# A change to a kernel

A Trainium2 kernel in Tile for eight cores. Each change is traced through the code before it is run; then its result is given, and at the end why.

## The inputs

From the reference program:

~~~python
kernel_name = 'mk_adj_preln_d1_adj_r2_7eca2c'
_drawn_inputs = setup_float32
def setup_float32(seed: int=0):
    np.random.seed(seed)
    _w = jnp.asarray
    def _rec_inputs():
        import jax
        import jax.numpy as jnp
        _gk = jax.random.key(0)
        x = -0.0002928 + 1 * jax.random.normal(jax.random.fold_in(_gk, 1), (8, 1024, 256), jnp.float32)
        _a = jax.random.bernoulli(jax.random.fold_in(_gk, 2), 0.00390625, (1024, 1024))
        _af = _a.astype(jnp.float32)
        adj = _af
        return (x, adj)
    x, adj = _rec_inputs()
    def _L0_gnn_setup():
        import jax, jax.numpy as jnp
        import numpy as np
        B, N, D, H = (4, 1024, 256, 8)
        HD = D // H
        key = jax.random.key(0)
        ks = jax.random.split(key, 10)
        x = jax.random.normal(ks[0], (B, N, D), dtype=jnp.float32)
        adj = (jax.random.uniform(ks[1], (N, N)) < 0.1).astype(jnp.float32)
        s = 1.0 / np.sqrt(D)
        Wq = jax.random.normal(ks[2], (D, D), dtype=jnp.float32) * s
        Wk = jax.random.normal(ks[3], (D, D), dtype=jnp.float32) * s
        Wv = jax.random.normal(ks[4], (D, D), dtype=jnp.float32) * s
        Wo = jax.random.normal(ks[5], (D, D), dtype=jnp.float32) * s
        bq = jnp.zeros((D,), jnp.float32)
        bk = jnp.zeros((D,), jnp.float32)
        bv = jnp.zeros((D,), jnp.float32)
        bo = jnp.zeros((D,), jnp.float32)
        return {'x': x, 'adj': adj, 'Wq': Wq, 'bq': bq, 'Wk': Wk, 'bk': bk, 'Wv': Wv, 'bv': bv, 'Wo': Wo, 'bo': bo}
    _L0_gnn_all = _L0_gnn_setup()
    _L0_gnn_in = {k: v for k, v in _L0_gnn_all.items() if k in ('Wq', 'bq', 'Wk', 'bk', 'Wv', 'bv', 'Wo', 'bo')}
    del _L0_gnn_all
    return {'x': x, 'adj': adj, 'L0_gnn_Wq': _L0_gnn_in['Wq'], 'L0_gnn_bq': _L0_gnn_in['bq'], 'L0_gnn_Wk': _L0_gnn_in['Wk'], 'L0_gnn_bk': _L0_gnn_in['bk'], 'L0_gnn_Wv': _L0_gnn_in['Wv'], 'L0_gnn_bv': _L0_gnn_in['bv'], 'L0_gnn_Wo': _L0_gnn_in['Wo'], 'L0_gnn_bo': _L0_gnn_in['bo']}
def setup_float32(seed=0):
    import zlib
    import numpy as np
    out = dict(_drawn_inputs(seed))
    spreads = {'L0_gnn_bq': (0.0, 0.664),
     'L0_gnn_bk': (0.0, 0.8),
     'L0_gnn_bv': (0.0, 0.1),
     'L0_gnn_bo': (0.0, 0.1)}
    factors = {}
    for name, (base, spread) in spreads.items():
        noise = np.random.default_rng([zlib.crc32(name.encode()), seed]).standard_normal(out[name].shape)
        drawn = base * np.exp(spread * noise) if base else spread * noise
        out[name] = jnp.asarray(drawn.astype(out[name].dtype))
    for name, factor in factors.items():
        out[name] = (out[name] * factor).astype(out[name].dtype)
    return out
def setup_inputs():
    return {k: jnp.asarray(v).astype(jnp.bfloat16) for k, v in setup_float32(0).items()}
~~~

## The kernel

This version passes the check below. Parts that the changes do not touch are left out, as marked.

~~~python
import math
import concourse.bass as bass
import concourse.tile as tile
from concourse import mybir
BF = mybir.dt.bfloat16
F32 = mybir.dt.float32
ACT = mybir.ActivationFunctionType
ALU = mybir.AluOpType
AX = mybir.AxisListType
N, D, H, HD = 1024, 256, 8, 32
NT = 8
EPS = 1e-5
SCALE = 1.0 / math.sqrt(HD)
CHUNKS = [(0, 2), (2, 2), (4, 2), (6, 1), (7, 1)]
VW = HD + 1
GROUPS = [(0,), (1,), (2,), (3,), (4,)]
EBUFS = 8
HORD = (0, 2, 1, 3)
ATS = [(0, 2), (2, 8)]
FLAG = 1
UZ = 18
QUIET = 24000
BIAS = 1500
SPLIT = 4
COLD = 5500
T0 = 6600
SAFE = 30.0
def input_shard_spec():
    cores = ("core_a", "core_b", "hbm")
    return {"x": (cores, None, None), "adj": (None, cores)}
def kernel(tc, ins, outs):
    nc = tc.nc
    out = outs[0]
    with tc.sbuf_pool(name="const", bufs=1) as cp:
        oki, kept = fast(tc, ins, out, cp)
        ok = nc.values_load(oki[:], min_val=0, max_val=1)
        with tc.If(ok == 0):
            fallback(tc, out, *kept)
class Task:
    def __init__(self, eng, dur, prio, fn, deps, ring=None, frees=None, fixed=None, flex=False, after=0, late=False):
        self.eng, self.dur, self.prio, self.fn, self.deps = eng, dur, prio, fn, deps
        self.ring, self.frees, self.fixed, self.flex, self.after = ring, frees, fixed, flex, after
        self.late = late
        self.end = None
def plan():
    steps = []
    for ci, (t0, nt) in enumerate(CHUNKS):
        kts = range(0, NT, 4 // nt)
        if ci == 0:
            steps += [(ci, t0, nt, hg, kt0) for kt0 in kts for hg in range(2)]
        else:
            steps += [(ci, t0, nt, hg, kt0) for hg in range(2) for kt0 in kts]
    ufirst = [2 * next(k for k, s in enumerate(steps) if s[0] == c) for c in range(len(CHUNKS))]
    return ufirst, 2 * len(steps), steps, None
def order(tasks):
    free = {"pe": 400, "act": 2300, "dve": 2200, "pool": 6800, "dma": 0, "sp": 8000}
    rings, ring_end, frees_left = [], {}, {}
    for t in tasks:
        if t.frees is not None:
            frees_left[t.frees] = frees_left.get(t.frees, 0) + 1
    todo, out, last_pe = list(tasks), [], 400
    def ready(t, eng):
        r = t.fixed if t.fixed is not None else 0
        for d in t.deps:
            if d.end is None:
                return None
            same = d.eng == eng
            r = max(r, d.end + (0 if d.eng == "dma" or eng == "act" == d.eng else 60 if same else 220 if d.eng == "pe" else 160) + t.after)
        if t.ring is not None and t.ring not in rings and len(rings) >= 2:
            old = rings[-2]
            if frees_left[old]:
                return None
            r = max(r, ring_end[old] + 160)
        return r
    while todo:
        best = None
        for t in todo:
            opts = [(t.eng, t.dur if not isinstance(t.dur, tuple) else t.dur[0])]
            if isinstance(t.eng, tuple):
                opts = list(zip(t.eng, t.dur))
            cand = None
            for eng, dur in opts:
                r = ready(t, eng)
                if r is None:
                    break
                s = max(r, free[eng])
                wait = s + dur + (BIAS if eng == "dve" and len(opts) > 1 else 0)
                if cand is None or wait < cand[3]:
                    cand = (s, eng, dur, wait)
            if cand and (best is None or (cand[0], t.prio) < (best[0], best[3].prio)):
                best = (*cand[:3], t)
        s, eng, dur, t = best
        if eng == "pe":
            n = int((s - free["pe"] - 100) // (210 if free["pe"] < COLD or t.late else 110))
            if n > 0:
                out.append((free["pe"], "gap", min(n, 40 if s < QUIET else 2)))
        t.eng = eng
        t.end = s + dur
        if eng != "dma":
            free[eng] = t.end
        if t.ring is not None and t.ring not in rings:
            rings.append(t.ring)
        if t.frees is not None:
            frees_left[t.frees] -= 1
            ring_end[t.frees] = max(ring_end.get(t.frees, 0), t.end)
        out.append((s, "task", t))
        todo.remove(t)
    out.sort(key=lambda e: e[0])
    return [(k, t) for _, k, t in out]
def fast(tc, ins, out, cp):
# ... lines 111 to 122 left out
    ):
        xs = cp.tile([128, NT, D], BF, name="xs")
        xv = x[0].rearrange("(t p) d -> p t d", p=128)
        W = {}
        for nm in ("Wq", "Wk", "Wv", "Wo"):
            W[nm] = cp.tile([128, 2, D], BF, name=nm)
        def loadw(eng, nm):
            eng.dma_start(out=W[nm][:], in_=ins["L0_gnn_" + nm].rearrange("(c p) e -> p c e", p=128))
        adjs = cp.tile([128, NT, 128], BF, name="adjs")
        av_ = adj.rearrange("(t p) k -> p t k", p=128)
        bqk = cp.tile([128, 3, 2], BF, name="bqk")
        bo = cp.tile([128, D], BF, name="bo")
        def loadb(eng, j, nm):
            eng.dma_start(out=bqk[:, j, :], in_=ins["L0_gnn_" + nm].rearrange("(c p) -> p c", p=128))
# ... lines 137 to 151 left out
        ident = cp.tile([128, 128], BF, name="ident")
        onesf = cp.tile([128, 128], BF, name="onesf")
        onesn = cp.tile([128, 128], BF, name="onesn")
# ... lines 155 to 159 left out
        KZ = cp.tile([128, 4, N], BF, name="KZ")
        zeros = cp.tile([128, 256], BF, name="zeros")
        nc.vector.memset(zeros[:], 0.0)
        nc.vector.memset(KZ[:, 0:2], 0.0)
        epst = cp.tile([128, 1], F32, name="epst")
        nc.gpsimd.memset(epst[:], EPS)
        expo = cp.tile([128, 4], F32, name="expo")
        nc.gpsimd.memset(expo[:], -0.5)
        bqk32 = cp.tile([128, 3, 2], F32, name="bqk32")
        V = cp.tile([128, NT, H, VW], BF, name="V")
        nc.gpsimd.memset(V[:, :, :, HD : HD + 1], 1.0)
        nc.gpsimd.memset(onesn[:], 1.0 / N)
        hsum = cp.tile([128, 2, 32], BF, name="hsum")
# ... lines 173 to 177 left out
        hT = cp.tile([128, 2, N], BF, name="hT")
        QT = cp.tile([128, 2, N], BF, name="QT")
        KT = cp.tile([128, 2, N], BF, name="KT")
        st = cp.tile([128, NT, 6], F32, name="st")
        mv = cp.tile([128, NT, 2], F32, name="mv")
        rstd = cp.tile([128, NT], F32, name="rstd")
        hn = cp.tile([128, NT, D], BF, name="hn")
        atm = [cp.tile([128, (b - a) * 128], BF, name=f"atm{a}") for a, b in ATS]
        ats = [cp.tile([128, NT, (b - a) * 128], BF, name=f"at{a}") for a, b in ATS]
        opened = {}
        lone = cp.tile([128, NT], F32, name="lone")
        diag = cp.tile([128, NT, 128], BF, name="diag")
        Vm = cp.tile([128, H * VW], BF, name="Vm")
        spare = [psA.tile([128, 512], F32, name="acc0")]
        tasks = []
        V_, S_, G_, T_ = "dve", "act", "pool", "pe"
        def add(eng, dur, prio, fn, deps=(), **kw):
            t = Task(eng, dur, prio, fn, [d for d in deps if d is not None], **kw)
            tasks.append(t)
            return t
        def due(u):
            return T0 + 920 * u
        def got(ns):
            return add("dma", 0, 0, None, fixed=ns)
        def busy(n):
            for _ in range(n):
                first = not begun
                begun.add(0)
                nc.tensor.matmul(
                    spare[0][:, 272:512], lhsT=zeros[:, 0:128], rhs=zeros[:, 0:240],
                    start=first, stop=False, skip_group_check=True,
                )
        begun = set()
        tens = {}
# ... lines 212 to 216 left out
        def bias32():
            nc.scalar.copy(bqk32[:, 0:2], bqk[:, 0:2])
        t_bias = add(S_, 100, due(0) - 1200, bias32, [b_in])
        t_stats, t_rstd, t_norm, t_h = {}, {}, {}, {}
        for p in range(4):
            base = due(4 * p) - 9500
            def stats(t):
                nc.vector.bn_stats(st[:, t, :], xs[:, t, :])
            def aggr(t):
                nc.vector.bn_aggr(mv[:, t, :], st[:, t, :])
            def rstd_(p):
                sl = slice(2 * p, 2 * p + 2)
                nc.scalar.activation(rstd[:, sl], mv[:, sl, 1], ACT.Ln, bias=epst[:])
                nc.scalar.activation(rstd[:, sl], rstd[:, sl], ACT.Exp, scale=-0.5)
            def rstd_pool(p):
                sl = slice(2 * p, 2 * p + 2)
                nc.gpsimd.tensor_scalar(rstd[:, sl], mv[:, sl, 1], EPS, None, ALU.add)
                nc.gpsimd.tensor_tensor(rstd[:, sl], rstd[:, sl], expo[:, 0:2], ALU.pow)
            def norm(t):
                nc.vector.tensor_scalar(
                    hn[:, t, :], xs[:, t, :], mv[:, t, 0:1], rstd[:, t : t + 1], ALU.subtract, ALU.mult
                )
            def flip(p, t):
                if t == 2 * p:
                    tens["pt", p] = psX.tile([128, 2, 256], BF, name="pt", tag="x")
                for kc in range(2):
                    nc.tensor.transpose(
                        tens["pt", p][:, kc, (t % 2) * 128 : (t % 2) * 128 + 128],
                        hn[:, t, kc * 128 : kc * 128 + 128], ident[:],
                    )
            def relu(p):
                nc.vector.tensor_scalar_max(hT[:, :, p * 256 : p * 256 + 256], tens.pop(("pt", p))[:], 0.0)
# ... lines 249 to 263 left out
        def proj_mm(key, p, nm, hg):
            if key not in tens:
                tens[key] = psX.tile([128, 2, 256], F32, name="ps_p", tag="x")
            for kc in range(2):
                nc.tensor.matmul(
                    tens[key][:, (nm, hg) != key[2], :], lhsT=W[nm][:, kc, hg * 128 : hg * 128 + 128],
                    rhs=hT[:, kc, p * 256 : p * 256 + 256], start=kc == 0, stop=kc == 1,
                )
        def proj_out(key, p, nm, hg, eng):
            dst, b = (QT, 0) if nm == "Wq" else (KT, 1)
            src = tens[key][:, (nm, hg) != key[2], :]
            cs = slice(p * 256, p * 256 + 256)
            if eng == V_:
                nc.vector.tensor_scalar_add(dst[:, hg, cs], src, bqk32[:, b, hg : hg + 1])
            else:
                nc.scalar.activation(dst[:, hg, cs], src, ACT.Identity, bias=bqk32[:, b, hg : hg + 1])
        def proj_both(key, p, nm):
            dst, b = (QT, 0) if nm == "Wq" else (KT, 1)
            nc.vector.tensor_tensor(
                dst[:, :, p * 256 : p * 256 + 256], tens[key][:],
                bqk32[:, b].unsqueeze(2).to_broadcast([128, 2, 256]), ALU.add,
            )
        def project(p, what, need, engs):
            key = ("proj", p, what[0])
            mms = [
# ... lines 289 to 304 left out
        ufirst, U, steps, hold = plan()
        for ci, p in ((1, 1), (2, 2), (3, 3)):
            project(p, (("Wq", 0), ("Wq", 1)), (due(ufirst[ci]) - 10000, due(ufirst[ci]) - 10000), None)
        def spread(hg, i):
            r = slice(32 * i, 32 * i + 32)
            nc.sync.dma_start(out=KZ[r, hg * 2 + i % 2, :], in_=KT[r, hg, :])
        t_z = {}
        for hg in range(2):
# ... lines 313 to 315 left out
        def projv_mm(p, j):
            if j == 0:
                tens["v", p] = psX.tile([128, 2, D], F32, name="ps_v", tag="x")
            t = 2 * p + j
            for kc in range(2):
                nc.tensor.matmul(
                    tens["v", p][:, j, :], lhsT=hT[:, kc, t * 128 : t * 128 + 128], rhs=W["Wv"][:, kc, :],
                    start=kc == 0, stop=kc == 1,
                )
        def projv_out(p):
            o = V[:, 2 * p : 2 * p + 2, :, 0:HD].rearrange("p t h d -> p (t h) d")
            nc.vector.tensor_copy(o, tens.pop(("v", p))[:].rearrange("p t (h d) -> p (t h) d", d=HD))
        for p in range(4):
            mm = [
                add(T_, 230, due(4 * p + 6), lambda p=p, j=j: projv_mm(p, j), [t_h[p], wv_in], ring=("v", p))
                for j in range(2)
            ]
            t_v[p] = add(V_, 600, due(4 * p + 7), lambda p=p: projv_out(p), mm, frees=("v", p))
        t_at, t_diag = {}, {}
        def adj_mm(j):
            t0, t1 = ATS[j]
            tens["at", j] = pa = psX.tile([128, t1 - t0, 128], BF, name="pa", tag="x")
            for t in range(t0, t1):
                nc.tensor.transpose(pa[:, t - t0, :], adjs[:, t, :], ident[:])
        def adj_out(j):
            nc.vector.tensor_copy(atm[j][:], tens.pop(("at", j))[:].rearrange("p t q -> p (t q)"))
        def adj_enter(j):
            block = tc.collective(
                replica_groups=[list(range(8))], shared_outs=[ats[j][:]], sems=1, stream=f"adj{j}"
            )
            opened["adj", j] = block, block.__enter__()
        def adj_share(j):
            block, cc = opened.pop(("adj", j))
            inc = cc.remote_dma_broadcast_einops(
                ats[j][:], atm[j][:], remote_sem=cc.sems[0], repeat="R p f -> S p R f"
            )
            cc.wait_inc(cc.sems[0], inc, acquire=[ats[j][:]])
            block.__exit__(None, None, None)
        def at_ap(k0, k1, t0, t1):
            j = int(t0 >= ATS[1][0])
            return ats[j][:, k0:k1, (t0 - ATS[j][0]) * 128 : (t1 - ATS[j][0]) * 128]
        def degree_mm(t0, nt):
            tens["deg", t0] = ps = psX.tile([128, nt], F32, name="ps_deg", tag="x")
            for j in range(nt):
                for kt in range(NT):
                    nc.tensor.matmul(
                        ps[:, j : j + 1], lhsT=at_ap(kt, kt + 1, t0 + j, t0 + j + 1)[:, 0, :], rhs=onesf[:, 0:1],
                        start=kt == 0, stop=kt == NT - 1,
                    )
        def degree_out(t0, nt):
            nc.vector.tensor_single_scalar(lone[:, t0 : t0 + nt], tens.pop(("deg", t0))[:], 0.0, ALU.is_equal)
        def degree_diag(t):
            nc.gpsimd.tensor_tensor(
                diag[:, t, :], ident[:], lone[:, t : t + 1].to_broadcast([128, 128]), ALU.mult
            )
        t_send = None
        for j, (t0, t1) in enumerate(ATS):
            en = add(G_, 300, -9000 + j, lambda j=j: adj_enter(j), [t_send])
            mm = add(T_, 70 * (t1 - t0), due(7 * j) - 4000, lambda j=j: adj_mm(j), [adj_in[j], ident_in], ring=("at", j))
            o = add(V_, 66 + 67 * (t1 - t0), due(7 * j) - 4000, lambda j=j: adj_out(j), [mm], frees=("at", j))
            t_send = add(G_, 300, due(7 * j) - 4000, lambda j=j: adj_share(j), [o, en])
            there = add("dma", 2900 if j == 0 else 6000, 0, None, [t_send])
            for t in range(t0, t1):
                t_at[t] = there
        for ci, (t0, nt) in enumerate(CHUNKS):
            need = due(ufirst[ci] + 9) if ci < 2 else due(ufirst[ci] - 5)
            mm = add(T_, 260 * nt, need, lambda t0=t0, nt=nt: degree_mm(t0, nt),
                     [t_at[t0]], ring=("deg", t0))
            o = add(V_, 75, need, lambda t0=t0, nt=nt: degree_out(t0, nt), [mm], frees=("deg", t0))
            for t in range(t0, t0 + nt):
                t_diag[t] = add(G_, 400, need, lambda t=t: degree_diag(t), [o])
        def mean_mm(part):
            if part == 0:
                tens["mean"] = psX.tile([128, H * VW], F32, name="ps_m", tag="x")
            for t in range(2 * part, 2 * part + 2):
                nc.tensor.matmul(
                    tens["mean"][:], lhsT=onesn[:], rhs=V[:, t].rearrange("p h d -> p (h d)"),
                    start=t == 0, stop=t == NT - 1,
                )
        mm = [
            add(T_, 240, due(18), lambda part=part: mean_mm(part), [t_v[p] for p in range(4)], ring="mean")
            for part in range(4)
        ]
        t_mean = add(V_, 340, due(19), lambda: nc.vector.tensor_copy(Vm[:], tens.pop("mean")[:]), mm, frees="mean")
        cb = cp.tile([128, D], F32, name="cb")
        bvb = cp.tile([128, 2, 128], BF, name="bvb")
        bo_in = got(8200)
        def bvb_():
            for c in range(2):
                nc.vector.tensor_scalar_mul(bvb[:, c, :], onesf[:], bqk32[:, 2, c : c + 1])
        def cb_mm():
            tens["cb"] = psX.tile([128, D], F32, name="psc", tag="x")
            for c in range(2):
                nc.tensor.matmul(tens["cb"][:], lhsT=bvb[:, c, :], rhs=W["Wo"][:, c, :], start=c == 0, stop=c == 1)
        t1 = add(G_, 130, due(20), lambda: nc.gpsimd.tensor_copy(bqk32[:, 2], bqk[:, 2]), [bo_in])
        t1 = add(V_, 300, due(21), bvb_, [t1])
        t1 = add(T_, 230, due(21), cb_mm, [t1, wo_in], ring="cb")
        t_cb = add(V_, 335, due(22), lambda: nc.vector.tensor_tensor(cb[:], tens.pop("cb")[:], bo[:], ALU.add), [t1],
                   frees="cb")
        sqr = cp.tile([128, 2, 2, N], BF, name="sqr")
        nrm = cp.tile([128, 1], BF, name="nrm")
        nrow = cp.tile([1, 2, 32], F32, name="nrow")
        bnd = cp.tile([1, 32], F32, name="bnd")
        okm = cp.tile([1, 1], F32, name="okm")
        okall = cp.tile([1, 8], F32, name="okall")
        okf = cp.tile([1, 1], F32, name="okf")
        oki = cp.tile([1, 1], mybir.dt.int32, name="oki")
        def guard_sq(i, hg, half):
            src = (QT, KT)[i]
            sl = slice(half * 512, half * 512 + 512)
            nc.gpsimd.tensor_tensor(sqr[:, i, hg, sl], src[:, hg, sl], src[:, hg, sl], ALU.mult)
        def guard_mm(j):
            i, half = divmod(j, 2)
            if j == 0:
                tens["g"] = psX.tile([128, 512], F32, name="ps_g", tag="x")
            for hg in range(2):
                nc.tensor.matmul(
                    tens["g"][32 * j : 32 * j + 32, :], lhsT=hsum[:, hg, :],
                    rhs=sqr[:, i, hg, half * 512 : half * 512 + 512], start=hg == 0, stop=hg == 1,
                    tile_position=(0, 32 * j), skip_group_check=True,
                )
        def guard_max():
            nc.vector.reduce_max(nrm[:], tens.pop("g")[:], axis=AX.X)
        def guard_row():
            tens["gb"] = ps = psX.tile([1, 128], F32, name="ps_b", tag="x")
            nc.tensor.matmul(ps[:], lhsT=nrm[:], rhs=ident[:], start=True, stop=True)
        def guard_bound():
            row = tens.pop("gb")[:].rearrange("o (i f h) -> o i h f", i=2, f=2)
            nc.vector.reduce_max(nrow[:], row, axis=AX.X)
            nc.vector.tensor_tensor(bnd[:], nrow[:, 0], nrow[:, 1], ALU.mult)
            nc.vector.reduce_max(okm[:], bnd[:], axis=AX.X)
        def guard_flag():
            nc.vector.tensor_single_scalar(okall[:], okall[:], (SAFE / SCALE) ** 2, ALU.is_le)
            nc.vector.tensor_reduce(okf[:], okall[:], axis=AX.X, op=ALU.min)
            nc.vector.tensor_copy(oki[:], okf[:])
        gm = []
        for i in (1, 0):
            for half in range(2):
                src = t_k if i == 1 else t_q
                gm += [
                    add(G_, 1107, due(26 if i == 1 else 36), lambda i=i, hg=hg, half=half: guard_sq(i, hg, half),
                        [src[p, hg] for p in (2 * half, 2 * half + 1)])
                    for hg in range(2)
                ]
        mm = [add(T_, 450, due(42), lambda j=j: guard_mm(j), gm, ring="g") for j in range(4)]
        t1 = add(V_, 600, due(42), guard_max, mm, frees="g")
        t1 = add(T_, 60, due(42), guard_row, [t1], ring="gb")
        t_ok = add(V_, 240, due(42), guard_bound, [t1], frees="gb")
        accs, Es = {(0, 0): spare[0]}, {}
        fresh = {(0, 0)}
        def scores(u):
            k, hp = divmod(u, 2)
            ci, t0, nt, hg, kt0 = steps[k]
            ktn, nq = 4 // nt, nt * 128
            qs = slice(t0 * 128, t0 * 128 + nq)
            tens["S", u] = S = psS.tile([128, 2, ktn, nq], F32, name="S", tag="s")
            for kj in range(ktn):
                for j in range(2):
                    kt = kt0 + kj
                    ks = slice(kt * 128, kt * 128 + 128)
                    if u >= UZ:
                        r, w, lhsT = 64 * j, 64, KZ[64 * j : 64 * j + 64, hg * 2 + hp, ks]
                    else:
                        r = 32 * HORD[hp * 2 + j]
                        w, lhsT = 32, KT[r : r + 32, hg, ks]
                    nc.tensor.matmul(
                        S[:, j, kj, :], lhsT=lhsT, rhs=QT[r : r + w, hg, qs], start=True, stop=True,
                        tile_position=(r, 0),
                    )
        def expo_(u):
            k, hp = divmod(u, 2)
            ci, t0, nt, hg, kt0 = steps[k]
            if hp == 0:
                Es[k] = ep.tile([128, 4, 4 // nt, nt * 128], BF, name="E")
            nc.scalar.activation(Es[k][:, 2 * hp : 2 * hp + 2], tens.pop(("S", u))[:], ACT.Exp, scale=SCALE)
        def masked(u, a, b, eng):
            k = u // 2
            ci, t0, nt, hg, kt0 = steps[k]
            ktn, nq = 4 // nt, nt * 128
            E = Es[k]
            am = at_ap(kt0, kt0 + ktn, t0, t0 + nt)
            if eng == G_:
                nc.gpsimd.tensor_tensor(E[:, a], E[:, a], am, ALU.mult)
            else:
                nc.vector.tensor_tensor(
                    E[:, a:b], E[:, a:b], am.unsqueeze(1).to_broadcast([128, b - a, ktn, nq]), ALU.mult
                )
        def attend(u):
            k, hp = divmod(u, 2)
            ci, t0, nt, hg, kt0 = steps[k]
            new = (ci, hg) not in accs
            if (ci, hg) in fresh:
                fresh.remove((ci, hg))
                new = True
            elif new:
                accs[ci, hg] = psA.tile([128, 512], F32, name=f"acc{hg}")
            acc = spare[0] = accs[ci, hg]
            for i in (2 * hp + 1, 2 * hp):
                for kj in range(4 // nt):
                    for q in range(nt):
                        o = q * 4 * VW + HORD[i] * VW
                        nc.tensor.matmul(
                            acc[:, o : o + VW], lhsT=Es[k][:, i, kj, q * 128 : q * 128 + 128],
                            rhs=V[:, kt0 + kj, hg * 4 + HORD[i], :], start=new, stop=False, skip_group_check=True,
                        )
                        new = False
        t_exp, t_att, t_fill = {}, {}, {}
        t_on = {}
        for u in range(U):
            k, hp = divmod(u, 2)
            ci, t0, nt, hg, kt0 = steps[k]
            kps = sorted({(kt0 + j) // 2 for j in range(4 // nt)})
            qps = sorted({(t0 + j) // 2 for j in range(nt)})
            deps = [t_k[p, hg] for p in kps] if u < UZ else [t_z[hg, HORD[2 * hp]], t_z[hg, HORD[2 * hp + 1]]]
            deps += [t_q[p, hg] for p in qps]
            if u >= 2:
                deps.append(t_exp[u - 2])
            t_fill[u] = add(T_, 390, due(u) - 9000, lambda u=u: scores(u), deps)
            deps = [t_fill[u]] + ([t_exp[u - 1]] if u else [])
            if hp == 0 and k >= EBUFS:
                deps += [t_att[2 * (k - EBUFS)], t_att[2 * (k - EBUFS) + 1]]
            t_exp[u] = add(S_, 904, due(u), lambda u=u: expo_(u), deps)
            amd = [t_at[t0]]
            late = 2500 if u < U - 8 else -4000 if u < U - 4 else -16000
            if hp == 0:
                ms = [
                    add((V_, G_) if u < U - 6 else V_, (335, 1107), due(u + 1) + late,
                        lambda e=V_, u=u: masked(u, 0, 1, e), [t_exp[u]] + amd, flex=True),
                    add(V_, 335, due(u + 1) + late, lambda u=u: masked(u, 1, 2, V_), [t_exp[u]] + amd),
                ]
            elif u % SPLIT == 1 and u < U - 6:
                ms = [
                    add((V_, G_), (335, 1107), due(u + 1) + late,
                        lambda e=V_, u=u: masked(u, 2, 3, e), [t_exp[u]] + amd, flex=True),
                    add(V_, 335, due(u + 1) + late, lambda u=u: masked(u, 3, 4, V_), [t_exp[u]] + amd),
                ]
            else:
                ms = [add(V_, 602, due(u + 1) + late, lambda u=u: masked(u, 2, 4, V_), [t_exp[u]] + amd)]
            vs = [t_v[p] for p in kps]
            t_att[u] = add(T_, 200, due(u + 2) + late + abs(late), lambda u=u: attend(u), ms + vs, late=u >= U - 3)
            t_att[u].acc = (ci, hg)
        def f1_mm(ci, hg):
            t0, nt = CHUNKS[ci]
            for q in range(nt):
                nc.tensor.matmul(
                    accs[ci, hg][:, q * 4 * VW : (q + 1) * 4 * VW], lhsT=diag[:, t0 + q, :],
                    rhs=Vm[:, hg * 4 * VW : (hg + 1) * 4 * VW], start=False, stop=True, skip_group_check=True,
                )
        def a4(ci, hg):
            nt = CHUNKS[ci][1]
            return accs[ci, hg][:, 0 : nt * 4 * VW].rearrange("p (q h d) -> p q h d", q=nt, d=VW)
        def f1_rec(ci, hg):
            rec = tens["rec", ci, hg] = wp.tile([128, CHUNKS[ci][1], 4], F32, name="rec")
            nc.vector.reciprocal(rec[:], a4(ci, hg)[:, :, :, HD])
        def f1_on(ci, hg):
            nt = CHUNKS[ci][1]
            on = tens["on", ci, hg] = wp.tile([128, nt, 4, HD], BF, name=f"on{hg}")
            nc.vector.tensor_tensor(
                on[:], a4(ci, hg)[:, :, :, 0:HD],
                tens.pop(("rec", ci, hg))[:].unsqueeze(3).to_broadcast([128, nt, 4, HD]), ALU.mult,
            )
        def f2_mm(ci, hg):
            nt = CHUNKS[ci][1]
            on = tens.pop(("on", ci, hg))
            pt = tens["ptO", ci, hg] = psX.tile([128, nt * 128], BF, name="ptO", tag="x")
            for q in range(nt):
                nc.tensor.transpose(
                    pt[:, q * 128 : q * 128 + 128], on[:, q].rearrange("p h d -> p (h d)"), ident[:]
                )
        def f2_out(ci, hg):
            oT = tens["oT", ci, hg] = wp.tile([128, CHUNKS[ci][1] * 128], BF, name=f"oT{hg}")
            nc.vector.tensor_copy(oT[:], tens.pop(("ptO", ci, hg))[:])
        group_of = {ci: g for g, cs in enumerate(GROUPS) for ci in cs}
        mines = {}
        def f3_mm(ci, q):
            tens["po", ci, q] = po = psX.tile([128, D], F32, name="po", tag="x")
            for hg in range(2):
                nc.tensor.matmul(
                    po[:], lhsT=tens["oT", ci, hg][:, q * 128 : q * 128 + 128], rhs=W["Wo"][:, hg, :],
                    start=hg == 0, stop=False,
                )
            nc.tensor.matmul(po[:], lhsT=ident[:], rhs=xs[:, CHUNKS[ci][0] + q, :], start=False, stop=True)
        def f3_out(ci, q):
            t = CHUNKS[ci][0] + q
            g = group_of[ci]
            g0 = CHUNKS[GROUPS[g][0]][0]
            nc.vector.tensor_tensor(mines[g][:, t - g0, :], tens.pop(("po", ci, q))[:], cb[:], ALU.add)
        def enter(g):
            every = cp.tile([128, 8, mines[g].shape[1], D], BF, name=f"every{g}")
            flag = [okall[:]] if g == FLAG else []
            block = tc.collective(replica_groups=[list(range(8))], shared_outs=[every[:]] + flag, sems=1, stream=g)
            opened[g] = block, block.__enter__(), every, flag
        def share(g):
            g0 = CHUNKS[GROUPS[g][0]][0]
            block, cc, every, flag = opened.pop(g)
            inc = cc.remote_dma_broadcast_einops(
                every[:], mines[g][:], remote_sem=cc.sems[0], repeat="R p t d -> S p R t d"
            )
            if flag:
                inc += cc.remote_dma_broadcast_einops(
                    okall[:], okm[:], remote_sem=cc.sems[0], repeat="R p f -> S p (R f)"
                )
            cc.wait_inc(cc.sems[0], inc, acquire=[every[:]] + flag)
            block.__exit__(None, None, None)
            gn = mines[g].shape[1]
            ov = out.rearrange("r (t p) d -> p r t d", p=128)
            for t in range(gn):
                nc.sync.dma_start(out=ov[:, :, g0 + t, :], in_=every[:, :, t, :])
        ready = {}
        before = None
        for ci, (t0, nt) in enumerate(CHUNKS):
            g = group_of[ci]
            if g not in mines:
                mines[g] = cp.tile([128, sum(CHUNKS[c][1] for c in GROUPS[g]), D], BF, name=f"mine{g}")
            last = ufirst[ci] + 16 // (2 // nt) - 1
            need = due(last + 4) - 12000
            t_o = []
            for hg in range(2):
                mine_att = [t for t in t_att.values() if t.acc == (ci, hg)]
                m = add(T_, 60 * nt + 50, need, lambda ci=ci, hg=hg: f1_mm(ci, hg),
                        mine_att + [t_mean] + [t_diag[t] for t in range(t0, t0 + nt)], late=ci == len(CHUNKS) - 1)
                r = add(V_, 110 * nt, need, lambda ci=ci, hg=hg: f1_rec(ci, hg), [m])
                on = add(V_, 170 * nt, need, lambda ci=ci, hg=hg: f1_on(ci, hg), [r])
                t_on[ci, hg] = on
                f = add(T_, 60 * nt + 50, need, lambda ci=ci, hg=hg: f2_mm(ci, hg), [on, ident_in], ring=("ptO", ci, hg),
                        late=ci == len(CHUNKS) - 1)
                t_o.append(add(V_, 70 + 130 * nt, need, lambda ci=ci, hg=hg: f2_out(ci, hg), [f],
                               frees=("ptO", ci, hg)))
            outs_ = []
            for q in range(nt):
                m = add(T_, 340, need, lambda ci=ci, q=q: f3_mm(ci, q), t_o + [wo_in], ring=("po", ci, q),
                        late=ci == len(CHUNKS) - 1)
                outs_.append(add(V_, 335, need, lambda ci=ci, q=q: f3_out(ci, q), [m, t_cb],
                                 frees=("po", ci, q)))
            ready.setdefault(g, []).extend(outs_)
            if ci == GROUPS[g][-1]:
                en = add(G_, 400, need - 5000, lambda g=g: enter(g), [t_att[last - 4], before])
                sh = add(G_, 600, need, lambda g=g: share(g), [en] + ready[g] + ([t_ok] if g == FLAG else []),
                         after=(3000, 3000, 1500, 800, 0)[g])
                before = sh
                if g == FLAG:
                    add(V_, 230, due(U - 6), guard_flag, [sh], after=9000)
        for t in t_att.values():
            ci, hg = t.acc
            if ci and (ci - 1, hg) in t_on:
                t.deps.append(t_on[ci - 1, hg])
        gap_at = 0
        busy(1)
        for kind, t in order(tasks):
            if kind == "gap":
                busy(t)
            elif t.fn:
                if t.flex:
                    t.fn(t.eng)
                else:
                    t.fn()
    return oki, (ats, QT, KT, V, xs, cb, W["Wo"], ident)
def fallback(tc, out, ats, QT, KT, V, xs, cb, Wo, ident):
    nc = tc.nc
# ... lines 675 to 679 left out
    ):
        mine = fp.tile([128, NT, D], BF, name="fmine")
        AT = fp.tile([128, NT, N], BF, name="AT")
        for a, (t0, t1) in zip(ats, ATS):
            nc.vector.tensor_copy(AT[:, :, t0 * 128 : t1 * 128], a[:])
        with tc.For_i(0, NT) as t:
            pm = fX.tile([128, NT, 128], BF, name="fpt")
            for kt in range(NT):
                nc.tensor.transpose(pm[:, kt, :], AT[:, kt, bass.ds(t * 128, 128)], ident[:])
            madd = fw.tile([128, NT, 128], F32, name="madd")
            nc.vector.tensor_scalar(madd[:], pm[:], 1.0, 1e9, ALU.subtract, ALU.mult)
            on = fw.tile([128, D], BF, name="fon")
            Qt = fw.tile([128, 2, 128], BF, name="fQ")
            nc.vector.tensor_copy(Qt[:], QT[:, :, bass.ds(t * 128, 128)])
            for h in range(H):
                r = 32 * (h % 4)
                S = fS.tile([128, N], F32, name="fS")
# ... lines 697 to 702 left out
                sm = fw.tile([128, N], F32, name="fsm")
# ... lines 704 to 706 left out
                mx = fw.tile([128, 1], F32, name="fmx")
                nc.vector.reduce_max(mx[:], sm[:], axis=AX.X)
                nc.vector.tensor_scalar_mul(mx[:], mx[:], -1.0)
                P = fw.tile([128, N], BF, name="fP")
                den = fw.tile([128, 1], F32, name="fden")
                nc.scalar.activation(P[:], sm[:], ACT.Exp, bias=mx[:], accum_out=den[:])
                nc.vector.reciprocal(den[:], den[:])
                pt = fX.tile([128, NT, 128], BF, name="fpt")
                for kt in range(NT):
                    nc.tensor.transpose(pt[:, kt, :], P[:, kt * 128 : kt * 128 + 128], ident[:])
                PT = fw.tile([128, NT, 128], BF, name="fPT")
                nc.vector.tensor_copy(PT[:], pt[:])
                o = fX.tile([128, HD], F32, name="fo")
# ... lines 720 to 724 left out
            po = fX.tile([128, 2, 128], BF, name="fpo")
            for hg in range(2):
                nc.tensor.transpose(po[:, hg, :], on[:, hg * 128 : hg * 128 + 128], ident[:])
            oT = fw.tile([128, 2, 128], BF, name="foT")
            nc.vector.tensor_copy(oT[:], po[:])
            pr = fX.tile([128, D], F32, name="fpr")
            for hg in range(2):
                nc.tensor.matmul(pr[:], lhsT=oT[:, hg, :], rhs=Wo[:, hg, :], start=hg == 0, stop=hg == 1)
            res = fw.tile([128, D], F32, name="fres")
# ... lines 734 to 738 left out
        every = fp.tile([128, 8, NT, D], BF, name="fevery")
        with tc.collective(replica_groups=[list(range(8))], shared_outs=[every[:]], sems=1) as cc:
            inc = cc.remote_dma_broadcast_einops(
                every[:], mine[:], remote_sem=cc.sems[0], repeat="R p t d -> S p R t d"
            )
            cc.wait_inc(cc.sems[0], inc, acquire=[every[:]])
        ov = out.rearrange("r (t p) d -> p r t d", p=128)
        for t in range(NT):
            nc.sync.dma_start(out=ov[:, :, t, :], in_=every[:, :, t, :])
~~~

## The check

Each version is built for the chip and then run in the instruction-level simulator with its race detector on. The run must end, and the outputs must be finite and agree with the reference within bounds. A version can fail by a data race, a semaphore race, a deadlock, NaN or inf, wrong values, a read of memory that it has not written, or a refusal by the build. The simulator fills memory that was never written with NaN and refuses most reads of bytes that still belong to an earlier tile. Tile gives a tile its slot at its first write; tiles of one tag take their slots in the order in which the code first writes them, while other ready work may be reordered; a deadlock over slots is found when the kernel is built.

## Change 1, to the kernel above

~~~diff
--- before.py
+++ after.py
@@ -11,9 +11,8 @@
 NT = 8
 EPS = 1e-5
 SCALE = 1.0 / math.sqrt(HD)
-CHUNKS = [(0, 2), (2, 2), (4, 2), (6, 1), (7, 1)]
+CHUNKS = [(0, 256), (256, 256), (512, 256), (768, 128), (896, 64), (960, 64)]
 VW = HD + 1
-GROUPS = [(0,), (1,), (2,), (3,), (4,)]
 EBUFS = 8
 HORD = (0, 2, 1, 3)
 ATS = [(0, 2), (2, 8)]
@@ -36,6 +35,9 @@
         ok = nc.values_load(oki[:], min_val=0, max_val=1)
         with tc.If(ok == 0):
             fallback(tc, out, *kept)
+def blocks(ci):
+    r0, nq = CHUNKS[ci]
+    return [(r // 128, r % 128, min(nq, 128)) for r in range(r0, r0 + nq, 128)]
 class Task:
     def __init__(self, eng, dur, prio, fn, deps, ring=None, frees=None, fixed=None, flex=False, after=0, late=False):
         self.eng, self.dur, self.prio, self.fn, self.deps = eng, dur, prio, fn, deps
@@ -44,12 +46,12 @@
         self.end = None
 def plan():
     steps = []
-    for ci, (t0, nt) in enumerate(CHUNKS):
-        kts = range(0, NT, 4 // nt)
+    for ci, (r0, nq) in enumerate(CHUNKS):
+        kts = range(0, NT, 512 // nq)
         if ci == 0:
-            steps += [(ci, t0, nt, hg, kt0) for kt0 in kts for hg in range(2)]
+            steps += [(ci, r0, nq, hg, kt0) for kt0 in kts for hg in range(2)]
         else:
-            steps += [(ci, t0, nt, hg, kt0) for hg in range(2) for kt0 in kts]
+            steps += [(ci, r0, nq, hg, kt0) for hg in range(2) for kt0 in kts]
     ufirst = [2 * next(k for k, s in enumerate(steps) if s[0] == c) for c in range(len(CHUNKS))]
     return ufirst, 2 * len(steps), steps, None
 def order(tasks):
@@ -204,7 +206,7 @@
                 first = not begun
                 begun.add(0)
                 nc.tensor.matmul(
-                    spare[0][:, 272:512], lhsT=zeros[:, 0:128], rhs=zeros[:, 0:240],
+                    spare[0][0:64, 272:512], lhsT=zeros[:, 0:64], rhs=zeros[:, 0:240],
                     start=first, stop=False, skip_group_check=True,
                 )
         begun = set()
@@ -351,15 +353,15 @@
             )
             cc.wait_inc(cc.sems[0], inc, acquire=[ats[j][:]])
             block.__exit__(None, None, None)
-        def at_ap(k0, k1, t0, t1):
-            j = int(t0 >= ATS[1][0])
-            return ats[j][:, k0:k1, (t0 - ATS[j][0]) * 128 : (t1 - ATS[j][0]) * 128]
+        def at_ap(k0, k1, r0, r1):
+            j = int(r0 >= ATS[1][0] * 128)
+            return ats[j][:, k0:k1, r0 - ATS[j][0] * 128 : r1 - ATS[j][0] * 128]
         def degree_mm(t0, nt):
             tens["deg", t0] = ps = psX.tile([128, nt], F32, name="ps_deg", tag="x")
             for j in range(nt):
                 for kt in range(NT):
                     nc.tensor.matmul(
-                        ps[:, j : j + 1], lhsT=at_ap(kt, kt + 1, t0 + j, t0 + j + 1)[:, 0, :], rhs=onesf[:, 0:1],
+                        ps[:, j : j + 1], lhsT=at_ap(kt, kt + 1, (t0 + j) * 128, (t0 + j + 1) * 128)[:, 0, :], rhs=onesf[:, 0:1],
                         start=kt == 0, stop=kt == NT - 1,
                     )
         def degree_out(t0, nt):
@@ -377,7 +379,7 @@
             there = add("dma", 2900 if j == 0 else 6000, 0, None, [t_send])
             for t in range(t0, t1):
                 t_at[t] = there
-        for ci, (t0, nt) in enumerate(CHUNKS):
+        for ci, (t0, nt) in enumerate([(0, 2), (2, 2), (4, 2), (6, 1), (7, 1)]):
             need = due(ufirst[ci] + 9) if ci < 2 else due(ufirst[ci] - 5)
             mm = add(T_, 260 * nt, need, lambda t0=t0, nt=nt: degree_mm(t0, nt),
                      [t_at[t0]], ring=("deg", t0))
@@ -465,9 +467,9 @@
         fresh = {(0, 0)}
         def scores(u):
             k, hp = divmod(u, 2)
-            ci, t0, nt, hg, kt0 = steps[k]
-            ktn, nq = 4 // nt, nt * 128
-            qs = slice(t0 * 128, t0 * 128 + nq)
+            ci, r0, nq, hg, kt0 = steps[k]
+            ktn = 512 // nq
+            qs = slice(r0, r0 + nq)
             tens["S", u] = S = psS.tile([128, 2, ktn, nq], F32, name="S", tag="s")
             for kj in range(ktn):
                 for j in range(2):
@@ -484,16 +486,16 @@
                     )
         def expo_(u):
             k, hp = divmod(u, 2)
-            ci, t0, nt, hg, kt0 = steps[k]
+            ci, r0, nq, hg, kt0 = steps[k]
             if hp == 0:
-                Es[k] = ep.tile([128, 4, 4 // nt, nt * 128], BF, name="E")
+                Es[k] = ep.tile([128, 4, 512 // nq, nq], BF, name="E")
             nc.scalar.activation(Es[k][:, 2 * hp : 2 * hp + 2], tens.pop(("S", u))[:], ACT.Exp, scale=SCALE)
         def masked(u, a, b, eng):
             k = u // 2
-            ci, t0, nt, hg, kt0 = steps[k]
-            ktn, nq = 4 // nt, nt * 128
+            ci, r0, nq, hg, kt0 = steps[k]
+            ktn = 512 // nq
             E = Es[k]
-            am = at_ap(kt0, kt0 + ktn, t0, t0 + nt)
+            am = at_ap(kt0, kt0 + ktn, r0, r0 + nq)
             if eng == G_:
                 nc.gpsimd.tensor_tensor(E[:, a], E[:, a], am, ALU.mult)
             else:
@@ -502,7 +504,7 @@
                 )
         def attend(u):
             k, hp = divmod(u, 2)
-            ci, t0, nt, hg, kt0 = steps[k]
+            ci, r0, nq, hg, kt0 = steps[k]
             new = (ci, hg) not in accs
             if (ci, hg) in fresh:
                 fresh.remove((ci, hg))
@@ -511,11 +513,11 @@
                 accs[ci, hg] = psA.tile([128, 512], F32, name=f"acc{hg}")
             acc = spare[0] = accs[ci, hg]
             for i in (2 * hp + 1, 2 * hp):
-                for kj in range(4 // nt):
-                    for q in range(nt):
+                for kj in range(512 // nq):
+                    for q, (_, _, n) in enumerate(blocks(ci)):
                         o = q * 4 * VW + HORD[i] * VW
                         nc.tensor.matmul(
-                            acc[:, o : o + VW], lhsT=Es[k][:, i, kj, q * 128 : q * 128 + 128],
+                            acc[0:n, o : o + VW], lhsT=Es[k][:, i, kj, q * 128 : q * 128 + n],
                             rhs=V[:, kt0 + kj, hg * 4 + HORD[i], :], start=new, stop=False, skip_group_check=True,
                         )
                         new = False
@@ -523,9 +525,9 @@
         t_on = {}
         for u in range(U):
             k, hp = divmod(u, 2)
-            ci, t0, nt, hg, kt0 = steps[k]
-            kps = sorted({(kt0 + j) // 2 for j in range(4 // nt)})
-            qps = sorted({(t0 + j) // 2 for j in range(nt)})
+            ci, r0, nq, hg, kt0 = steps[k]
+            kps = sorted({(kt0 + j) // 2 for j in range(512 // nq)})
+            qps = [r0 // 256]
             deps = [t_k[p, hg] for p in kps] if u < UZ else [t_z[hg, HORD[2 * hp]], t_z[hg, HORD[2 * hp + 1]]]
             deps += [t_q[p, hg] for p in qps]
             if u >= 2:
@@ -535,7 +537,7 @@
             if hp == 0 and k >= EBUFS:
                 deps += [t_att[2 * (k - EBUFS)], t_att[2 * (k - EBUFS) + 1]]
             t_exp[u] = add(S_, 904, due(u), lambda u=u: expo_(u), deps)
-            amd = [t_at[t0]]
+            amd = [t_at[r0 // 128]]
             late = 2500 if u < U - 8 else -4000 if u < U - 4 else -16000
             if hp == 0:
                 ms = [
@@ -552,61 +554,60 @@
             else:
                 ms = [add(V_, 602, due(u + 1) + late, lambda u=u: masked(u, 2, 4, V_), [t_exp[u]] + amd)]
             vs = [t_v[p] for p in kps]
-            t_att[u] = add(T_, 200, due(u + 2) + late + abs(late), lambda u=u: attend(u), ms + vs, late=u >= U - 3)
+            t_att[u] = add(T_, 200 if nq > 64 else 400, due(u + 2) + late + abs(late), lambda u=u: attend(u), ms + vs, late=u >= U - 3)
             t_att[u].acc = (ci, hg)
         def f1_mm(ci, hg):
-            t0, nt = CHUNKS[ci]
-            for q in range(nt):
+            for q, (t, off, n) in enumerate(blocks(ci)):
                 nc.tensor.matmul(
-                    accs[ci, hg][:, q * 4 * VW : (q + 1) * 4 * VW], lhsT=diag[:, t0 + q, :],
+                    accs[ci, hg][0:n, q * 4 * VW : (q + 1) * 4 * VW], lhsT=diag[:, t, off : off + n],
                     rhs=Vm[:, hg * 4 * VW : (hg + 1) * 4 * VW], start=False, stop=True, skip_group_check=True,
                 )
         def a4(ci, hg):
-            nt = CHUNKS[ci][1]
-            return accs[ci, hg][:, 0 : nt * 4 * VW].rearrange("p (q h d) -> p q h d", q=nt, d=VW)
+            bs = blocks(ci)
+            return accs[ci, hg][0 : bs[0][2], 0 : len(bs) * 4 * VW].rearrange("p (q h d) -> p q h d", q=len(bs), d=VW)
         def f1_rec(ci, hg):
-            rec = tens["rec", ci, hg] = wp.tile([128, CHUNKS[ci][1], 4], F32, name="rec")
-            nc.vector.reciprocal(rec[:], a4(ci, hg)[:, :, :, HD])
+            bs = blocks(ci)
+            rec = tens["rec", ci, hg] = wp.tile([128, len(bs), 4], F32, name="rec")
+            nc.vector.reciprocal(rec[0 : bs[0][2]], a4(ci, hg)[:, :, :, HD])
         def f1_on(ci, hg):
-            nt = CHUNKS[ci][1]
-            on = tens["on", ci, hg] = wp.tile([128, nt, 4, HD], BF, name=f"on{hg}")
+            bs = blocks(ci)
+            n = bs[0][2]
+            on = tens["on", ci, hg] = wp.tile([128, len(bs), 4, HD], BF, name=f"on{hg}")
             nc.vector.tensor_tensor(
-                on[:], a4(ci, hg)[:, :, :, 0:HD],
-                tens.pop(("rec", ci, hg))[:].unsqueeze(3).to_broadcast([128, nt, 4, HD]), ALU.mult,
+                on[0:n], a4(ci, hg)[:, :, :, 0:HD],
+                tens.pop(("rec", ci, hg))[0:n].unsqueeze(3).to_broadcast([n, len(bs), 4, HD]), ALU.mult,
             )
         def f2_mm(ci, hg):
-            nt = CHUNKS[ci][1]
             on = tens.pop(("on", ci, hg))
-            pt = tens["ptO", ci, hg] = psX.tile([128, nt * 128], BF, name="ptO", tag="x")
-            for q in range(nt):
+            pt = tens["ptO", ci, hg] = psX.tile([128, CHUNKS[ci][1]], BF, name="ptO", tag="x")
+            for q, (_, _, n) in enumerate(blocks(ci)):
                 nc.tensor.transpose(
-                    pt[:, q * 128 : q * 128 + 128], on[:, q].rearrange("p h d -> p (h d)"), ident[:]
+                    pt[:, q * 128 : q * 128 + n], on[0:n, q].rearrange("p h d -> p (h d)"), ident[0:n, 0:n]
                 )
         def f2_out(ci, hg):
-            oT = tens["oT", ci, hg] = wp.tile([128, CHUNKS[ci][1] * 128], BF, name=f"oT{hg}")
+            oT = tens["oT", ci, hg] = wp.tile([128, CHUNKS[ci][1]], BF, name=f"oT{hg}")
             nc.vector.tensor_copy(oT[:], tens.pop(("ptO", ci, hg))[:])
-        group_of = {ci: g for g, cs in enumerate(GROUPS) for ci in cs}
         mines = {}
         def f3_mm(ci, q):
+            t, off, n = blocks(ci)[q]
             tens["po", ci, q] = po = psX.tile([128, D], F32, name="po", tag="x")
             for hg in range(2):
                 nc.tensor.matmul(
-                    po[:], lhsT=tens["oT", ci, hg][:, q * 128 : q * 128 + 128], rhs=W["Wo"][:, hg, :],
+                    po[0:n], lhsT=tens["oT", ci, hg][:, q * 128 : q * 128 + n], rhs=W["Wo"][:, hg, :],
                     start=hg == 0, stop=False,
                 )
-            nc.tensor.matmul(po[:], lhsT=ident[:], rhs=xs[:, CHUNKS[ci][0] + q, :], start=False, stop=True)
+            nc.tensor.matmul(po[0:n], lhsT=ident[:, off : off + n], rhs=xs[:, t, :], start=False, stop=True)
         def f3_out(ci, q):
-            t = CHUNKS[ci][0] + q
-            g = group_of[ci]
-            g0 = CHUNKS[GROUPS[g][0]][0]
-            nc.vector.tensor_tensor(mines[g][:, t - g0, :], tens.pop(("po", ci, q))[:], cb[:], ALU.add)
+            n = blocks(ci)[q][2]
+            nc.vector.tensor_tensor(
+                mines[ci][:, q, :], tens.pop(("po", ci, q))[0:n], cb[0:n], ALU.add
+            )
         def enter(g):
-            every = cp.tile([128, 8, mines[g].shape[1], D], BF, name=f"every{g}")
+            every = cp.tile([blocks(g)[0][2], 8, len(blocks(g)), D], BF, name=f"every{g}")
             flag = [okall[:]] if g == FLAG else []
             block = tc.collective(replica_groups=[list(range(8))], shared_outs=[every[:]] + flag, sems=1, stream=g)
             opened[g] = block, block.__enter__(), every, flag
         def share(g):
-            g0 = CHUNKS[GROUPS[g][0]][0]
             block, cc, every, flag = opened.pop(g)
             inc = cc.remote_dma_broadcast_einops(
                 every[:], mines[g][:], remote_sem=cc.sems[0], repeat="R p t d -> S p R t d"
@@ -617,23 +618,22 @@
                 )
             cc.wait_inc(cc.sems[0], inc, acquire=[every[:]] + flag)
             block.__exit__(None, None, None)
-            gn = mines[g].shape[1]
             ov = out.rearrange("r (t p) d -> p r t d", p=128)
-            for t in range(gn):
-                nc.sync.dma_start(out=ov[:, :, g0 + t, :], in_=every[:, :, t, :])
+            for q, (t, off, n) in enumerate(blocks(g)):
+                nc.sync.dma_start(out=ov[off : off + n, :, t, :], in_=every[:, :, q, :])
         ready = {}
         before = None
-        for ci, (t0, nt) in enumerate(CHUNKS):
-            g = group_of[ci]
-            if g not in mines:
-                mines[g] = cp.tile([128, sum(CHUNKS[c][1] for c in GROUPS[g]), D], BF, name=f"mine{g}")
-            last = ufirst[ci] + 16 // (2 // nt) - 1
+        for ci, (r0, nq) in enumerate(CHUNKS):
+            g = ci
+            nt = len(blocks(ci))
+            mines[g] = cp.tile([blocks(ci)[0][2], nt, D], BF, name=f"mine{g}")
+            last = ufirst[ci] + nq // 16 - 1
             need = due(last + 4) - 12000
             t_o = []
             for hg in range(2):
                 mine_att = [t for t in t_att.values() if t.acc == (ci, hg)]
                 m = add(T_, 60 * nt + 50, need, lambda ci=ci, hg=hg: f1_mm(ci, hg),
-                        mine_att + [t_mean] + [t_diag[t] for t in range(t0, t0 + nt)], late=ci == len(CHUNKS) - 1)
+                        mine_att + [t_mean] + [t_diag[b[0]] for b in blocks(ci)], late=ci == len(CHUNKS) - 1)
                 r = add(V_, 110 * nt, need, lambda ci=ci, hg=hg: f1_rec(ci, hg), [m])
                 on = add(V_, 170 * nt, need, lambda ci=ci, hg=hg: f1_on(ci, hg), [r])
                 t_on[ci, hg] = on
@@ -648,13 +648,12 @@
                 outs_.append(add(V_, 335, need, lambda ci=ci, q=q: f3_out(ci, q), [m, t_cb],
                                  frees=("po", ci, q)))
             ready.setdefault(g, []).extend(outs_)
-            if ci == GROUPS[g][-1]:
-                en = add(G_, 400, need - 5000, lambda g=g: enter(g), [t_att[last - 4], before])
-                sh = add(G_, 600, need, lambda g=g: share(g), [en] + ready[g] + ([t_ok] if g == FLAG else []),
-                         after=(3000, 3000, 1500, 800, 0)[g])
-                before = sh
-                if g == FLAG:
-                    add(V_, 230, due(U - 6), guard_flag, [sh], after=9000)
+            en = add(G_, 400, need - 5000, lambda g=g: enter(g), [t_att[last - 4], before])
+            sh = add(G_, 600, need, lambda g=g: share(g), [en] + ready[g] + ([t_ok] if g == FLAG else []),
+                     after=(3000, 3000, 1500, 800, 800, 0)[g])
+            before = sh
+            if g == FLAG:
+                add(V_, 230, due(U - 6), guard_flag, [sh], after=9000)
         for t in t_att.values():
             ci, hg = t.acc
             if ci and (ci - 1, hg) in t_on:
~~~

### Trace

1. The diff, in order:
- `CHUNKS` now holds (row, rows) in six entries, the last two of 64 rows. `GROUPS` goes and `blocks(ci)` gives (tile, offset, rows).
- `plan` steps by `512 // nq`.
- `busy` writes `spare[0][0:64, 272:512]`.
- `at_ap` takes rows, and `degree_mm` multiplies by 128. The degree loop has its own five pairs.
- `scores`, `expo_`, `masked` and `attend` use `nq`. `attend` writes `acc[0:n]`.
- `f1_*`, `f2_*` and `f3_*` work on n query rows (tags rec, on, oT, x).
- `mines` and `every` get 64 partitions for g=4,5. `share` stores to `ov[off : off + n, ...]`.
- There are six collectives, with `after` of six entries.

2. Step counts. For nq=256, `range(0, 8, 2)` gives 4 trips and 8 steps. For nq=128 there are 4 steps, and for nq=64 `range(0, 8, 8)` gives [0], so 2 steps. The total is 24+4+2+2 = 32, so U=64 as before. `ufirst` is 0, 16, 32, 48, 56, 60. `last = ufirst[ci] + nq // 16 - 1` gives 15, 31, 47, 55, 59, 63, each the chunk's true last u. `t_att[last - 4]` at g=5 is 59, which exists. The degree loop reads `ufirst[0..4]` and fills `t_diag[0..7]`; the consumers ask only for `t_diag[b[0]]`, with 7 for both small chunks.

3. Are the score shapes legal at nq=64? S is [128, 2, 8, 64] F32: 4096 bytes, two banks, with j choosing the bank and each kj taking 256 bytes of it. A trip at u=56 has k=28, kt0=0, kt 0..7, and query columns 896:960. Row tiles 0 and 64 write different banks, so different row tiles do not meet in one. Each matmul is a group by itself, so a later start clears bits and not data. E is [128, 4, 8, 64], 4096 bytes as before. `qps = [r0 // 256]` is 0, 1, 2, 3, 3, 3, the halves that hold those rows.

4. Mask slices. For r0=0, j=0 and columns are 0:256. For r0=256, j=1 and they are 0:256. For r0=960, j=1 and 960-256 = 704:768, which ends exactly at 768. `am` is [128, 8, 64], matching `E[:, a]` on GpSimd and the broadcast on VectorE. The degree call passes `(t0 + j) * 128`, the same bytes as before. These slices agree.

5. Accumulators. At u=56 the first `attend` matmul has start=True on `acc[0:64, o:o+33]`. The Trainium skill's PSUM page says such a matmul clears the whole bank over the quadrants written, here 0 and 1. The other heads' first matmuls find clear bits and overwrite; later kj add. Does `busy` then touch quadrants left uncleared? It writes only 0:64, the same two quadrants, in columns 272:512, past the 264 used at most. In the first chunk its lone start on 0:64 precedes `attend`'s full-width start on the same tile, which clears all four quadrants. With the old 128 rows it would have reached 64:128 of a chunk 4 tile. The narrowed line prevents that.

6. `f1_mm` for ci=5: blocks give (7, 64, 64), so lhsT is `diag[:, 7, 64:128]` and the output row m gets lone(960+m)·Vm, added onto set bits in columns 0:132. `a4` reads `[0:64, 0:132]`, all written. `rec[0 : bs[0][2]]` is written on 64 partitions and read as `[0:n]`; `on` likewise. The unwritten upper half is never read.

7. Transpose with n=64: in_ is `on[0:64]` viewed as [64, 128], identity `ident[0:64, 0:64]`, and the output is [128, 64] bf16. Contraction is 64 on both operands and all of `pt` is written before `f2_out` copies it. The count 64 is even, so pairs fill aligned words. Its row tile is 64 high, but the bank is its own x slot, so no other row tile writes there meanwhile. `f3_mm` has lhsT `oT[:, 0:64]`, then `ident[:, off : off + n]` against `xs[:, 7, :]`, which selects rows off..off+63: the right residual. `f3_out` reads `po[0:64]` and `cb[0:64]`, both starting at partition 0, and `cb` is the same on every partition because `bvb` is a broadcast and `bo` is loaded for all.

8. Can slots or order deadlock? `attend(60)` depends on `t_on[4, 0]` through the final loop, so the reader of acc0 is emitted before its replacement. From the first `attend` on, `spare[0]` names the tile last attended, and chunk ci+1's tile under a tag cannot precede chunk ci's last attend there. The E rule ties exp of k=30 to attends of k=22. Rings of tag x open only when `frees_left` of the one before last is zero. For oT, f2_out(5,0) follows attend 61, whose exp is two ACT slots of 904 ns after that of attend 59, while f3_mm(4,0) comes about 1500 ns after attend 59 by the table, and f2_out(5,0) needs a similar chain again, so the old oT0 is read first. The pool depth itself is in an omitted line.

9. Collectives. Is a 64-partition broadcast handled? `okall` is already sent from one partition by the same call, and `inc` is returned by that call and passed to `wait_inc`, so no constant depends on 128. `en` depends on `before`, so streams 0 to 5 open and close in one order on each core; `after` has six entries for g=0..5. Streams number eight with the two adj ones; no printed line limits them. `every` [64, 8, 1, 256] to `ov[off : off + 64, :, 7, :]` matches [64, 8, 256]; offsets 0 and 64 are disjoint and together cover tile 7.

10. Space. One more `every` costs 4096 bytes and one more `mine` 512 per partition, about 4.6 KB. The pool depths of the fast part and of the fallback are omitted, so the total cannot be formed. Printed const tiles come to roughly 114 KB.

11. Weighing. No fault is found in shapes, bits, order or coverage of rows. What remains open is space for the extra 4.6 KB and an unseen use of `CHUNKS`. The riskiest new access is the filler beside a half-height accumulator, closed by `spare[0][0:64, 272:512]`. The forecast is that the version passes.

Verdict before the run: it passes the check (chance of passing: 80 in 100).

### Result

The version passed the check.

## Why change 1 passed

A near version read memory that it had not written, or went out of bounds:

~~~text
concourse.bass_interp.WorkerFailure: Worker process crashed during simulation: 1 (exit code 1), 2 (exit code 1), 3 (exit code 1), 4 (exit code 1), 5 (exit code 1), 6 (exit code 1), 7 (exit code 1), 8 (exit code 1)
Worker 1 raised RuntimeError: Attempt to read data for psum tensor acc1_1913 (id: 121) accessed memory that's potentially conflicting with
- acc1_1553 (line 513, id: 104)
(The other workers' errors are in this exception's `raised`, and on stderr.)
~~~

From that version to this one:

~~~diff
--- before.py
+++ after.py
@@ -207,5 +207,5 @@
                 begun.add(0)
                 nc.tensor.matmul(
-                    spare[0][:, 272:512], lhsT=zeros[:, 0:128], rhs=zeros[:, 0:240],
+                    spare[0][0:64, 272:512], lhsT=zeros[:, 0:64], rhs=zeros[:, 0:240],
                     start=first, stop=False, skip_group_check=True,
                 )
~~~

Halving the last chunks leaves half-height accumulators in full tiles. In the two 64-row chunks, `attend` starts only `acc[0:n, o : o + VW]` with n = 64. By the Trainium skill's PSUM page, a start clears written bits over the bank in only the 32-partition quadrants written, so here quadrants 0 and 1. The filler in `busy` aims at the accumulator last attended, through `acc = spare[0] = accs[ci, hg]`. After its very first call it runs with start False.

The passing line `spare[0][0:64, 272:512]` keeps the filler inside those two quadrants, where the start has cleared the bits: its first write in a tile overwrites, and later ones add to its own zeros.

The near version differs only there. Its filler covered all 128 partitions, so on 64:128 it met bits left by the earlier tile and had to add, which is a read. The message says so: a read of `acc1_1913` conflicted with `acc1_1553`. The message names the tiles but not the instruction; since only the filler's line differs, and a full-height chunk's start clears all four quadrants, the reader is the filler in a 64-row chunk. The rule refusing such a read is the checker's.

In the old kernel every chunk's `attend` wrote `acc[:, o : o + VW]`, so all four quadrants were cleared first.

On the chip (not run), the near version would probably do no damage: the sums on 64:128 are never read, as `a4` takes `[0 : bs[0][2]]`.

The trace in hindsight. The forecast was right. Step 5 decided it: it took the start as clearing quadrants 0 and 1 only, and held the filler to the same two. It saw that the old width "would have reached 64:128" but did not say that the result is a read of the earlier tile.

Step 9 is false in "`okall` is already sent from one partition": `okm[:]`, a [1, 1] tile, is sent, and `okall[:]` receives.

Step 3 is loose in "the halves that hold those rows": the 256-row blocks are quarters of the 1024 rows.

Steps 8 and 10 rest on pool depths in left-out lines, and step 7's "`bo` is loaded for all" rests on a load that is left out too. The pass settles step 11's open points for this build: the extra 4608 bytes per partition fit, and no unseen use of `CHUNKS` broke the run. It also settles that eight streams are accepted.

To carry over. When a change makes an accumulating PSUM matmul write fewer partitions, check every other start=False matmul into that tile, fillers included: keep it within the bank and the 32-partition quadrants that a start matmul into that tile writes first, and, on columns already written there, within the partitions written, or memset the tile to 0 there first.
